# A change to a kernel

A Trainium2 kernel in raw Bass. Each change is traced through the code before it is run; then its result is given, and at the end why.

## The inputs

From the reference program:

~~~python
kernel_name = 'mk_decoder_postln_d2_seqx_r4_0848f8'
~~~

The reference program's inputs, by name, type and shape:

~~~text
x: float32 [4, 512, 256]
ctx_1024: float32 [4, 512, 256]
mask_BxSxS2_ik0: int32 [4, 512, 512]
L0_attn_W_qkv: float32 [256, 3072]
L0_attn_W_out: float32 [1024, 256]
L0_attn_b_out: float32 [256]
L0_xattn_Wq: float32 [256, 256]
L0_xattn_bq: float32 [256]
L0_xattn_Wk: float32 [256, 256]
L0_xattn_bk: float32 [256]
L0_xattn_Wv: float32 [256, 256]
L0_xattn_bv: float32 [256]
L0_xattn_rel_pos_emb: float32 [255, 16]
L0_ffn_gate_w: float32 [8, 256]
L0_ffn_w1: float32 [8, 1024, 256]
L0_ffn_w2: float32 [8, 256, 1024]
L0_ffn_w3: float32 [8, 1024, 256]
L1_attn_norm_w: float32 [4, 256]
L1_attn_W_in: float32 [4, 1024, 256]
L1_attn_conv_w: float32 [4, 512, 4]
L1_attn_conv_b: float32 [4, 512]
L1_attn_W_x: float32 [4, 96, 512]
L1_attn_W_dt: float32 [4, 512, 64]
L1_attn_b_dt: float32 [4, 512]
L1_attn_A_log: float32 [4, 512, 16]
L1_attn_D: float32 [4, 512]
L1_attn_W_out: float32 [4, 256, 512]
L1_xattn_qkv_w: float32 [768, 256]
L1_xattn_qkv_b: float32 [768]
L1_xattn_sa_out_w: float32 [256, 256]
L1_xattn_sa_out_b: float32 [256]
L1_xattn_in_proj_w: float32 [768, 256]
L1_xattn_in_proj_b: float32 [768]
L1_xattn_mha_out_w: float32 [256, 256]
L1_xattn_mha_out_b: float32 [256]
L1_xattn_lin1_w: float32 [1024, 256]
L1_xattn_lin1_b: float32 [1024]
L1_xattn_lin2_w: float32 [256, 1024]
L1_xattn_lin2_b: float32 [256]
L1_xattn_ln1_g: float32 [256]
L1_xattn_ln1_b: float32 [256]
L1_xattn_ln2_g: float32 [256]
L1_xattn_ln2_b: float32 [256]
L1_xattn_ln3_g: float32 [256]
L1_xattn_ln3_b: float32 [256]
L1_ffn_w_gate: float32 [1024, 256]
L1_ffn_w_up: float32 [1024, 256]
L1_ffn_w_down: float32 [256, 1024]
~~~

## The kernel

This version passes the check below. Parts that the changes do not touch are left out, as marked.

~~~python
import math
from contextlib import ExitStack
import concourse.bass as bass
from concourse import mybir
F32 = mybir.dt.float32
BF16 = mybir.dt.bfloat16
I32 = mybir.dt.int32
ALU = mybir.AluOpType
ACT = mybir.ActivationFunctionType
AX = mybir.AxisListType
P = 128
EXPERT = 6144
NT_MOE = 39
CAP = 2048
W_QKV, W_AOUT, W_BQ, W_BK, W_BV = 0, 6144, 8192, 9216, 10240
W_INP, W_VAL, W_SA, W_MHA, W_LIN1, W_LIN2 = 0, 1536, 2048, 2560, 3072, 5120
PJ_A, PJ_BK, PJ_BQ, PJ_EV, PJ_EK, PJ_EQ, PJ_L1, PJ_N = 0, 16, 20, 24, 26, 28, 30, 38
TM_AV, TM_AO, TM_BV, TM_SA, TM_EV, TM_MHA, TM_L2, TM_N = 0, 8, 12, 16, 20, 24, 28, 32
TR_X, TR_C, TR_LNA, TR_LNB, TR_CB, TR_LND, TR_E1, TR_E2, TR_N = 0, 1, 2, 3, 4, 5, 6, 7, 8
LN_D, LN_N = 2, 9
AT_A, AT_B, AT_E, AT_N = 0, 32, 64, 80
OT_A, OT_B, OT_E, OT_N = 0, 8, 12, 14
LAG = 3
class Count:
    def __init__(self, n, p, batches=4):
        self.n, self.p, self.first = n, p, batches * p
    def one(self, b, u):
        return b * self.p + u
    def two(self, b, u):
        return b * (self.n - self.p) + (self.first + u - self.p)
    def __call__(self, b, u):
        return self.one(b, u) if u < self.p else self.two(b, u)
PJ, TM, TR = Count(PJ_N, PJ_EV), Count(TM_N, TM_SA), Count(TR_N, TR_CB)
AT, GT, OT = Count(AT_N, AT_E), Count(AT_N // 4, AT_E // 4), Count(OT_N, OT_E)
class LnCount:
    def __call__(self, b, i):
        return b * 2 + i if i < 2 else b + 8 if i == 2 else b * 6 + (9 + i)
LN = LnCount()
N_LAYER, N_BATCH, N_ITEM, N_STATE, N_STEP = 4, 4, 16, 16, 32
TURNS = ("cv0", "cv1", "cv2", "cv3", "o0", "o1", "xp", "o2", "dt0", "dt1", "dt2", "dt3", "o3",
         "z0", "z1", "z2", "z3", "t0", "t1", "xi0", "xi1", "xi2", "xi3")
O_SLOT = (8, 10, 13, 18)
CONV_SLOT = (9, 11, 15, 17)
EARLY = 26
def turns_of(i):
    return [x for x in TURNS if (x[0] == "o" and 0 < i) or (x[0] in "cdz" and -1 <= i < N_ITEM - 1)
            or (x == "xp" and -1 <= i < N_ITEM - 1) or (x[0] in "tx" and x != "xp" and i + 2 < N_ITEM)]
def turn(i, name):
    return sum(len(turns_of(k)) for k in range(-2, i)) + turns_of(i).index(name)
(R_ABO, R_BBV, R_SAB, R_L1G, R_L1B, R_INBV, R_MHAB, R_L2G, R_L2B, R_LIN2B, R_L3G, R_L3B) = range(12)
C_VB, C_QB, C_KB, C_L1B, C_BQ, C_BK, C_POS, C_N = 0, 2, 4, 6, 14, 18, 22, 26
M_CW, M_CB, M_DTB, M_D, M_NW, M_A, M_N = 0, 16, 20, 24, 28, 30, 94
ARENA = 47116
ROUND = 1.5 * 2.0 ** 23
LN64 = math.log(64.0)
def decoder(nc, d, out):
    B, S, D = d["x"].shape
    T = S // P
    KC = D // P
    NL = 4
    DI = 512
    NS = 16
    F = 1024
    FC = F // P
    NE = 8
    CI = DI // P
    with ExitStack() as ctx:
        def sb(name, shape, dt=F32):
            return ctx.enter_context(nc.sbuf_tensor(name, shape, dt))
        def sem(name):
            return ctx.enter_context(nc.semaphore(name))
        PS = ctx.enter_context(nc.psum_tensor("PS", [P, 8, 512], F32))
# ... lines 73 to 140 left out
        AR = sb("AR", [P, ARENA])
        class Arena:
            def __init__(self, at):
                self.at = at
# ... lines 145 to 162 left out
        def wv(at, kc, n):
            return AR[:, at:at + kc * n].rearrange("p (c n) -> p c n", c=kc)
        ar = Arena(33552)
        X = ar([P, T, D])
        XT = ar([P, KC, S])
        CT = ar([P, KC, S])
        R = ar([P, T, D])
# ... lines 170 to 220 left out
        m_xc = ar([P, CI, 512])
# ... lines 222 to 228 left out
        dgd = ar([P, CI, P])
# ... lines 230 to 295 left out
        sh_ps, sh_ev = sem("sh_ps"), sem("sh_ev")
# ... lines 297 to 301 left out
        d_bb, d_dA, d_bx, d_scan, d_hc, d_y, d_dd, d_yz = (sem("d_bb"), sem("d_dA"), sem("d_bx"), sem("d_scan"),
                                                             sem("d_hc"), sem("d_y"), sem("d_dd"), sem("d_yz"))
# ... lines 304 to 308 left out
        ORDER = (1, 2, 3, 0)
        def head(j, q, per):
            return 2 * j + q if per == 2 else 4 * (j // 2) + j % 2 + 2 * q
        def kmaj(a):
            return a.rearrange("(c p) n -> p c n", p=P)
# ... lines 314 to 322 left out
        def tile128(a, r):
            return a[bass.ds(r, 1)].rearrange("o p n -> p (o n)")
        class Own:
            def __init__(self, eng, s, base, per):
                self.eng, self.s, self.base, self.per, self.n = eng, s, base * per, per, 0
            def mark(self, ins):
                self.n += 1
                ins.then_inc(self.s, 1)
                return self.n
            def wait(self, n=None):
                self.eng.wait_ge(self.s, self.base + (self.n if n is None else n))
            def link(self, ins):
                self.mark(ins)
                self.wait()
            def close(self):
                assert self.n == self.per, (self.s.name, self.n, self.per)
        @block.sync
        def _(sp):
# ... lines 341 to 344 left out
            def load_x(b):
                sp.dma_start(x_in, d["x"][bass.ds(b, 1)].rearrange("o (t p) n -> p (o t) n", p=P)).then_inc(ld_x, 16)
                sp.dma_start(ctx_tok, d["ctx"][bass.ds(b, 1)].rearrange("o (t p) n -> p (o t) n", p=P)).then_inc(ld_x, 16)
# ... lines 348 to 356 left out
            def attention_loads(b, more):
                sp.wait_ge(av, GT.one(b, AT_B // 4))
                sp.dma_start(b_msk, d["mask"][bass.ds(b, 1)].rearrange("o (t p) n -> p (o t) n", p=P)).then_inc(ld_msk, 16)
                if more:
                    sp.wait_ge(tm_ev, TM.one(b, TM_BV))
                    sp.sem_inc(passed, 1)
                    load_x(b + 1)
                sp.wait_ge(ln_out, LN(b, 1) * T + T)
                sp.dma_start(d["x1"][bass.ds(b, 1)].rearrange("o (t p) n -> p (o t) n", p=P), X).then_inc(st_x1, 16)
# ... lines 366 to 370 left out
            def expert_loads(j, k):
                e = sp.value_load(e_list[0:1, bass.ds(j, 1)], min_val=0, max_val=NE - 1)
                sp.dma_start(xw[k], tile128(d["xw"], e)).then_inc(ld_ex[k], 16)
                r = sp.value_load(r_list[0:1, bass.ds(j, 1)], min_val=0, max_val=NE * CAP // P - 1)
                return r
# ... lines 376 to 386 left out
            def weights(l, what):
                if what == "in":
                    sp.dma_start(mWin, kmaj(d["m_win"][l])).then_inc(ld_win, 16)
                if what == "x":
                    sp.dma_start(mWx, kmaj(d["m_wx"][l])).then_inc(ld_wx, 16)
                    sp.dma_start(mWdt, d["m_wdt"][l]).then_inc(ld_wdt, 16)
                if what == "out":
                    sp.dma_start(mWout, kmaj(d["m_wout"][l])).then_inc(ld_wo, 16)
# ... lines 395 to 405 left out
            def c_out(j):
                sp.wait_ge(d_r0, 2 * j + 1)
                sp.dma_start(d["cs"][j % 2], m_r0[112:128, :]).then_inc(st_c, 16)
                sp.wait_ge(st_c, 16 * j + 16)
            def c_spread(j, n):
                if 4 * j + n // 4 > 0:
                    sp.wait_ge(d_hc, 2 * (N_STATE * j + n - 3))
                sp.dma_start(m_cb[:, n % 4, :], d["cs"][j % 2][n:n + 1, :].to_broadcast([P, 512])).then_inc(ld_c[n % 4], 16)
            def e_loads():
                sp.dma_start(winp, kmaj(d["winp"])).then_inc(ld_e, 16)
                sp.dma_start(wval, kmaj(d["wval"])).then_inc(ld_e, 16)
                sp.dma_start(wsa, kmaj(d["wsa"])).then_inc(ld_e, 16)
                sp.dma_start(wmha, kmaj(d["wmha"])).then_inc(ld_e, 16)
                sp.dma_start(wlin1, kmaj(d["wlin1"])).then_inc(ld_e, 16)
                sp.dma_start(wlin2, kmaj(d["wlin2"])).then_inc(ld_e, 16)
            c_out(0)
            for i in range(N_ITEM):
                l, b = i // B, i % B
                for n in range(N_STATE):
                    c_spread(i, n)
                    if n == 14 and (i + 1) % B == B - 1 and l + 1 < NL:
                        sp.wait_ge(sh_ps, turn(i, "z3") + 1)
                        weights(l + 1, "in")
                    if n == 1 and i == N_ITEM - 1:
                        sp.wait_ge(d_delta, 2 * N_ITEM)
                        sp.wait_ge(sh_ps, turn(i - 1, "z3") + 1)
                        e_loads()
                    if n == 11 and i + 1 < N_ITEM:
                        c_out(i + 1)
                    if n == 12 and (i + 1) % B == B - 1 and l + 1 < NL:
                        sp.wait_ge(sh_ps, turn(i, "dt3") + 1)
                        weights(l + 1, "x")
                    if n == 13 and b == 0 and l > 0:
                        sp.wait_ge(sh_ps, turn(i, "o3") + 1)
                        weights(l, "out")
            sp.wait_ge(sh_ev, turn(N_ITEM, "o3") + 1)
            sp.dma_start(c_x, d["x2"][0:1].rearrange("o (t p) n -> p (o t) n", p=P)).then_inc(ld_x2, 16)
            sp.dma_start(ctx_b, d["ctx"][0:1].rearrange("o (t p) n -> p (o t) n", p=P)).then_inc(ld_cb, 16)
            sp.dma_start(rep, d["rep"].rearrange("(o r) n -> o r n", o=1).to_broadcast([P, 12, D])).then_inc(ld_rep, 16)
            def next_loads(b):
                sp.wait_ge(tr_ps, TR.two(b, TR_LND) + 1)
                sp.sem_inc(passed, 1)
                sp.dma_start(c_x, d["x2"][bass.ds(b + 1, 1)].rearrange("o (t p) n -> p (o t) n", p=P)).then_inc(ld_x2, 16)
                sp.dma_start(ctx_b, d["ctx"][bass.ds(b + 1, 1)].rearrange("o (t p) n -> p (o t) n", p=P)).then_inc(ld_cb, 16)
            def store(b):
                sp.wait_ge(ln_out, LN(b, LN_N - 1) * T + T)
                sp.dma_start(out[bass.ds(b, 1)].rearrange("o (t p) n -> p (o t) n", p=P), X).then_inc(st_out, 16)
# ... lines 453 to 458 left out
        def _(pool):
# ... lines 460 to 466 left out
            pool.iota(r_cnt[:], pattern=[[CAP, NE]], base=0, channel_multiplier=0,
                      allow_small_or_imprecise_dtypes=True).then_inc(const_set, 1)
            pool.iota(l_thr[:], pattern=[[P, 16]], base=0, channel_multiplier=0,
                      allow_small_or_imprecise_dtypes=True).then_inc(const_set, 1)
            pool.iota(l_j[:], pattern=[[1, NT_MOE]], base=0, channel_multiplier=0,
                      allow_small_or_imprecise_dtypes=True).then_inc(const_set, 1)
            pool.iota(r_base[:], pattern=[[CAP, NE]], base=0, channel_multiplier=0,
                      allow_small_or_imprecise_dtypes=True).then_inc(const_set, 1)
            pool.iota(pri[:], pattern=[[-1, NE]], base=NE, channel_multiplier=0,
                      allow_small_or_imprecise_dtypes=True).then_inc(const_set, 1)
            pool.memset(from80[:], 1.0).then_inc(const_set, 1)
            pool.memset(from96[:], 1.0).then_inc(const_set, 1)
# ... lines 479 to 497 left out
            def scale(b, at, n, probs):
                s0 = AT(b, at)
                for i in range(n):
                    pool.wait_ge(den_ok, s0 + i + 1)
                    pool.tensor_tensor(probs[:, i % 4], probs[:, i % 4],
                                       rden[:, i % 4, :].rearrange("p (q o) -> p q o", o=1).to_broadcast([P, 2, 512]),
                                       ALU.mult).then_inc(scaled, 1)
# ... lines 505 to 530 left out
            def conv_weights(l, c):
                for k in range(4):
                    at = M_CW + 4 * c + k
                    ins = pool.tensor_scalar(dgc[:, 4 * c + k, :], ident[:], mcol[:, l, at:at + 1], None, ALU.mult)
                ins.then_inc(d_dg, 1)
            def direct_weights(l):
                for c in range(CI):
                    ins = pool.tensor_scalar(dgd[:, c, :], ident[:], mcol[:, l, M_D + c:M_D + c + 1], None, ALU.mult)
                ins.then_inc(d_dd, 1)
            def split(j, k):
                if k == 0:
                    pool.wait_ge(d_r0, 2 * j + 1)
                    pool.tensor_tensor(m_r1, m_r0, m_h1, ALU.subtract).then_inc(d_r1, 1)
                else:
                    pool.wait_ge(d_r0, 2 * j + 2)
                    pool.tensor_tensor(m_r2, m_r1, m_h2, ALU.subtract).then_inc(d_r1, 1)
            def series(j, hf):
                pool.wait_ge(d_w, 2 * j + hf + 1)
                pool.tensor_tensor(m_u[hf], m_u[hf], m_du[j % 2][:, 2 * hf:2 * hf + 2, :], ALU.mult)
            def linear(j, hf):
                h2 = slice(2 * hf, 2 * hf + 2)
                pool.wait_ge(d_lb, 2 * j + hf + 1)
                pool.tensor_tensor(m_dl[j % 2][:, h2, :], m_dl[j % 2][:, h2, :], m_t[:, h2, :], ALU.add).then_inc(d_lin, 1)
            def delta(j, hf):
                h2 = slice(2 * hf, 2 * hf + 2)
                pool.wait_ge(d_lin, 2 * j + hf + 1)
                pool.tensor_tensor(m_dl[j % 2][:, h2, :], m_dl[j % 2][:, h2, :], m_u[hf], ALU.add).then_inc(d_delta, 1)
            def delta_x(j, hf):
                h2 = slice(2 * hf, 2 * hf + 2)
                pool.wait_ge(d_delta, 2 * j + hf + 1)
                pool.tensor_tensor(m_du[j % 2][:, h2, :], m_dl[j % 2][:, h2, :], m_xc[:, h2, :], ALU.mult).then_inc(d_du, 1)
            def start_of(i, w):
                j = i + 1
                if i >= 0 and j % B == B - 1 and j // B + 1 < NL and w in CONV_SLOT:
                    if w == CONV_SLOT[0]:
                        pool.wait_ge(sh_ps, turn(i, "cv3") + 1)
                    conv_weights(j // B + 1, CONV_SLOT.index(w))
                if i >= 0 and i % B == B - 1 and w == 18:
                    pool.wait_ge(d_y, N_STEP * i + 2)
                    direct_weights(i // B + 1)
                if w == 13:
                    split(j, 0)
                if w == 14:
                    split(j, 1)
                if w in (20, 23):
                    series(j, w // 23)
                if w in (21, 25):
                    linear(j, w // 25)
                if w in (22, 26):
                    delta(j, w // 26)
                if w in (28, 30):
                    delta_x(j, w // 2 - 14)
            def weighted(W):
                i, w = W // N_STEP, W % N_STEP
                n = w // 2
                pool.wait_ge(d_scan, W + 1)
                if w % 2 == 0:
                    pool.wait_ge(ld_c[n % 4], 16 * (4 * i + n // 4 + 1))
                if W >= 3:
                    pool.wait_ge(d_y, W - 2)
                pool.tensor_tensor(m_HC[:, W % 3], m_H[:, W % 3, :].rearrange("p (c s) -> p c s", c=2),
                                   m_cb[:, n % 4:n % 4 + 1, :].to_broadcast([P, 2, 512]), ALU.mult).then_inc(d_hc, 1)
            for c in range(CI):
                conv_weights(0, c)
            direct_weights(0)
            for w in range(N_STEP):
                start_of(-1, w)
            for i in range(N_ITEM):
                for w in range(N_STEP):
                    weighted(N_STEP * i + w)
                    if i + 1 < N_ITEM:
                        start_of(i, w)
            with pool.Fori(0, B) as b:
                scale(b, AT_E, 16, e_probs)
        @block.scalar
        def _(act):
# ... lines 607 to 614 left out
            def tr_ev(u, dst, base):
                act.wait_ge(tr_ps, TR(base, u) + 1)
                act.activation(dst, PS[:, 6, :].rearrange("p (t q) -> p t q", q=P)
                               if len(dst.shape) == 3 else PS[:, 6, :], ACT.Copy).then_inc(tr_a, 1)
            def pj(b, u, dst, func=ACT.Copy, scale=1.0, bias=0.0):
                act.wait_ge(pj_ps, PJ(b, u) + 1)
                act.activation(dst, PS[:, u % 4, :], func, bias=bias, scale=scale).then_inc(pj_ev, 1)
            def pj_q(b, u, qT, c, nc, scale, bias):
                act.wait_ge(pj_ps, PJ(b, u) + 1)
                for k in range(2):
                    ins = act.activation(qT[:, k * nc + c, :], PS[:, u % 4, :], ACT.Identity,
                                         bias=bias[:, k, c:c + 1], scale=scale[:, k:k + 1])
                ins.then_inc(pj_ev, 1)
            def ln(b, i):
                act.wait_ge(ln_mv, LN(b, i) + 1)
                act.activation(std[:], mv[:, :, 1], ACT.Sqrt, bias=epsc[:, 0:1]).then_inc(ln_std, 1)
# ... lines 631 to 652 left out
            def project(b, prior=None):
                for u, dst in ((TR_X, XT), (TR_C, CT)):
                    tr_ev(u, dst[:, 0, :], b)
                    act.activation(dst[:, 1, :], PS[:, 7, :], ACT.Copy).then_inc(tr_v, 1)
                for c in range(8):
                    if c == 2 and prior is not None:
                        gate_exp(prior)
                    pj(b, PJ_A + 2 * c, a_qT[:, c, :], scale=0.125)
                    pj(b, PJ_A + 2 * c + 1, a_kT[:, c, :])
            def gate_exp(b):
                act.wait_ge(gate_in, b + 1)
                act.activation(g_t[4][:], g_t[2][:], ACT.Exp)
                act.activation(g_t[5][:], g_t[3][:], ACT.Exp).then_inc(gate_e, 1)
            def attention(b):
                attend(b, AT_A, 32, lambda i, q: PS[:, 2 * (i % 2) + q, :], True, probs, pT)
                for c in range(4):
                    pj(b, PJ_BK + c, b_kT[:, c, :], ACT.Identity, bias=cols[:, C_BK + c:C_BK + c + 1])
                ln(b, 0)
                tr_ev(TR_LNA, XT[:, 0, :], b)
                for c in range(4):
                    pj_q(b, PJ_BQ + c, b_qT, c, 4, qs_b, qb_b)
                attend(b, AT_B, 32, lambda i, q: b_S[:, i % 2, q, :], False, probs, pT)
                ln(b, 1)
                tr_ev(TR_LNB, XT[:, 0, :], b)
# ... lines 677 to 687 left out
            def token_T(j):
                act.wait_ge(x_tp, j + 1)
                act.activation(x_T, PS[:, 4, 0:KC * P].rearrange("p (c q) -> p c q", q=P), ACT.Copy).then_inc(x_tv, 1)
            token_T(0)
            def expert(j, last):
                for hf in range(2):
                    act.wait_ge(x_gu, j * 2 + (hf + 1))
                    act.sem_inc(passed, 1)
                    act.wait_ge(x_hd, j * 2)
                    act.activation(x_sg[:, hf], PS[:, 2 * hf, :].rearrange("p (c q) -> p c q", q=P), ACT.Silu).then_inc(x_si, 1)
                if not last:
                    token_T(j + 1)
            with act.Fori(0, NT_MOE - 1) as j:
                expert(j, False)
            expert(NT_MOE - 1, True)
            own = Own(act, act_own_x, 0, 0)
            of = {}
            def norm_sum(j):
                b = j % B
                if j < B:
                    act.wait_ge(ln_out, LN(b, 2) * T + T)
                else:
                    act.wait_ge(sh_ev, turn(j - 3, "o3") + 1)
                if j > 0:
                    act.wait_ge(sh_ps, turn(j - 3, "t1") + 1)
                for t in range(T):
                    ins = act.activation(m_hn[:, t, :], R_all[:, b, t, :], ACT.Square, accum_out=ss[:, t:t + 1])
                own.link(ins)
                act.activation(rms[:], ss[:], ACT.Sqrt, bias=epsc[:, 0:1], scale=1.0 / D).then_inc(d_ss, 1)
                act.preload_act_table_set("natural_log_exp_and_others")
            def norm(j):
                b = j % B
                act.wait_ge(d_rms, j + 1)
                for t in range(T):
                    act.activation(m_hn[:, t, :], R_all[:, b, t, :], ACT.Copy, scale=rms[:, t:t + 1]).then_inc(d_hn, 1)
            def taken(i, name):
                act.wait_ge(sh_ps, turn(i, name) + 1)
                return PS[:, 7, :]
            def xi_out(i, c):
                src = taken(i, f"xi{c}")
                act.activation(m_xi[:, c, 3:515], src, ACT.Copy).then_inc(sh_ev, 1)
            def opening(i, w):
                j = i + 2
                if w == 22:
                    norm_sum(j)
                if w == 25:
                    norm(j)
                if w in (27, 28):
                    c = w - 27
                    src = taken(i, f"t{c}")
                    at = M_NW + c
                    act.activation(m_hT[:, c, :], src, ACT.Copy, scale=mcol[:, j // B, at:at + 1]).then_inc(sh_ev, 1)
                if 29 <= w < 32:
                    xi_out(i, w - 29)
            def last_xi(i):
                xi_out(i, 3)
            def start_of(i, w):
                j = i + 1
                l = j // B
                if w == 0:
                    last_xi(i - 1)
                if w in (2, 4, 6, 8):
                    c = w // 2 - 1
                    src = taken(i, f"cv{c}")
                    act.activation(m_xc[:, c, :], src, ACT.Identity, bias=mcol[:, l, M_CB + c:M_CB + c + 1]).then_inc(sh_ev, 1)
                if w == 13:
                    if j > 0:
                        act.wait_ge(st_c, 16 * j)
                    src = taken(i, "xp")
                    act.activation(m_r0, src, ACT.Copy)
                    act.activation(m_h1, src, ACT.Copy, scale=from80[:, 0:1]).then_inc(d_r0, 1)
                    act.wait_ge(d_r0, 2 * j + 1)
                    act.sem_inc(sh_ev, 1)
                if w == 14:
                    act.wait_ge(d_r1, 2 * j + 1)
                    act.activation(m_h2, m_r1, ACT.Copy, scale=from96[:, 0:1]).then_inc(d_r0, 1)
                if w == 15 and j > 0:
                    act.wait_ge(d_delta, 2 * j)
                if 15 <= w < 19:
                    c = w - 15
                    src = taken(i, f"dt{c}")
                    bias = mcol[:, l, M_DTB + c:M_DTB + c + 1]
                    act.activation(m_t[:, c, :], src, ACT.Abs, bias=bias)
                    act.activation(m_dl[j % 2][:, c, :], src, ACT.Relu, bias=bias).then_inc(sh_ev, 1)
                if w == 15:
                    act.wait_ge(d_r1, 2 * j + 2)
                    act.activation(m_bc[j % 2], m_r2, ACT.Copy).then_inc(d_bc, 1)
                for hf in range(2):
                    h2 = slice(2 * hf, 2 * hf + 2)
                    t2, ts2, u2 = m_t[:, h2, :], m_du[j % 2][:, h2, :], m_u[hf]
                    if w == 19 + 2 * hf:
                        own.wait(of[j, hf, 1])
                        act.activation(t2, t2, ACT.Relu, bias=n_ln0[:, 0:1]).then_inc(d_lb, 1)
                        act.activation(u2, u2, ACT.Identity, bias=sq_c[:, 0:1]).then_inc(d_w, 1)
                    if w == 16 + 2 * hf:
                        act.wait_ge(sh_ev, turn(i, f"dt{2 * hf + 1}") + 1)
                        act.activation(ts2, t2, ACT.Exp, scale=-1.0).then_inc(d_t, 1)
                        of[j, hf, 0] = own.mark(act.activation(t2, t2, ACT.Relu, scale=-1.0, bias=pl64[:, 0:1]))
                    if w == 17 + 2 * hf:
                        own.wait(of[j, hf, 0])
                        own.mark(act.activation(t2, t2, ACT.Exp, bias=nl64[:, 0:1]))
                    if w == 18 + 2 * hf:
                        own.wait()
                        act.activation(t2, t2, ACT.Ln, bias=1.0)
                        act.wait_ge(d_min, 2 * j + hf + 1)
                        of[j, hf, 1] = own.mark(act.activation(u2, ts2, ACT.Square, scale=1.0 / math.sqrt(3.0), bias=sq_b[:, 0:1]))
                if 20 <= w < 24:
                    c = w - 20
                    src = taken(i, f"z{c}")
                    act.activation(m_sz[j % 2][:, c, :], src, ACT.Copy).then_inc(sh_ev, 1)
            def silus(i):
                if i + 1 < N_ITEM:
                    act.wait_ge(sh_ev, turn(i, "cv3") + 1)
                    act.activation(m_xc, m_xc, ACT.Silu).then_inc(d_xc, 1)
                if i >= 0:
                    act.wait_ge(sh_ev, turn(i - 1, "z3") + 1)
                    act.activation(m_sz[i % 2], m_sz[i % 2], ACT.Silu).then_inc(d_sz, 1)
                act.preload_act_table_set("natural_log_exp_and_others")
            def decay(W):
                i, w = W // N_STEP, W % N_STEP
                n, hf = w // 2, w % 2
                if w < 2:
                    act.wait_ge(d_delta, 2 * i + hf + 1)
                if W >= 4:
                    act.wait_ge(d_scan, W - 3)
                for c in range(2):
                    cc = 2 * hf + c
                    at = M_A + cc * NS + n
                    ins = act.activation(m_dA[:, W % 4, c, 1:512], m_dl[i % 2][:, cc, 1:512], ACT.Exp,
                                         scale=mcol[:, i // B, at:at + 1])
                ins.then_inc(d_dA, 1)
            act.preload_act_table_set("natural_log_exp_and_others")
            ln(0, 2)
            for w in range(22, N_STEP):
                opening(-2, w)
            for w in range(N_STEP):
                start_of(-1, w)
                if w == 2:
                    ln(1, 2)
                if w == 6:
                    ln(2, 2)
                if w == 7:
                    ln(3, 2)
                if w == 8:
                    silus(-1)
                opening(-1, w)
# ... lines 834 to 836 left out
            for i in range(N_ITEM):
                for w in range(N_STEP):
                    W = N_STEP * i + w
                    if i + 1 < N_ITEM:
                        start_of(i, w)
                    if W + 3 < N_STEP * N_ITEM:
                        decay(W + 3)
                    if w == 8:
                        silus(i)
                    if i + 2 < N_ITEM:
                        opening(i, w)
            with act.Fori(0, B) as b:
# ... lines 849 to 857 left out
                for c in range(KC):
                    pj_q(b, PJ_EQ + c, s_qT, c, KC, qs_e, qb_e)
                attend(b, AT_E, 16, lambda i, q: PS[:, 2 * (i % 2) + q, :], False, e_probs, e_pT)
                ln(b, 5)
                tr_ev(TR_E2, XT[:, 0, :], b)
# ... lines 863 to 881 left out
        def _(pe):
            pe.wait_ge(const_set, 22)
            pe.wait_ge(dve_set, 1)
            def tr(b, u, src, c0=0, ln=None):
                if u:
                    pe.wait_ge(tr_a, TR(b, u))
                    pe.wait_ge(tr_v, TR(b, u))
                for t in range(T):
                    if ln is not None:
                        pe.wait_ge(ln_out, LN(b, ln) * T + t + 1)
                    for c in range(KC):
                        ins = pe.transpose(PS[:, 6 + c, t * P:(t + 1) * P], src[:, t, (c0 + c) * P:(c0 + c + 1) * P], ident[:])
                ins.then_inc(tr_ps, 1)
            def pj(b, u, w, xT, c, kc=KC, p0=0):
                if u - p0 >= 4:
                    pe.wait_ge(pj_ev, PJ(b, u) - 3)
                for k in range(kc):
                    ins = pe.matmul(PS[:, u % 4, :], w[:, k, c * P:(c + 1) * P], xT[:, k, :],
                                    start=k == 0, stop=k == kc - 1)
                ins.then_inc(pj_ps, 1)
            def tm(b, u, xT, t, w, kc=KC, n0=0, n=D):
                if u >= 2:
                    pe.wait_ge(tm_ev, TM(b, u) - 1)
                for k in range(kc):
                    ins = pe.matmul(PS[:, 4 + u % 2, 0:n], xT[:, k, t * P:(t + 1) * P], w[:, k, n0:n0 + n],
                                    start=k == 0, stop=k == kc - 1)
                ins.then_inc(tm_ps, 1)
            def attend(b, at, n, qT, kT, V, per, ot, probs, pT, between=None):
                s0, g0, o0 = AT(b, at), GT(b, at // 4), OT(b, ot)
                wide = 64 if per == 2 else 32
                for i in range(n + LAG + 4):
# ... lines 913 to 938 left out
                    if x >= 0:
                        j, c = x // 4, x % 4
                        bank = j if per == 2 else j // 2
                        if c == 0:
                            pe.wait_ge(pt_a, s0 + 4 * j + 4)
                            pe.wait_ge(pt_v, s0 + 4 * j + 4)
                            if bank >= 2:
                                pe.wait_ge(o_sb, o0 + bank - 1)
                        for q in range(2):
                            h = head(j, q, per)
# ... lines 949 to 954 left out
            def rank(b):
                pe.wait_ge(top_ok, b + 1)
                pe.matmul(PS[:, 5, 0:T * NE], upper[:], g_t[6][:].rearrange("p t e -> p (t e)"), start=True, stop=True)
                pe.matmul(PS[:, 5, T * NE:2 * T * NE], ones[:], g_t[6][:].rearrange("p t e -> p (t e)"),
                          start=True, stop=True).then_inc(rank_ps, 1)
            def project(b, prior=None):
                pe.wait_ge(ld_x, (b + 1) * 32)
# ... lines 962 to 980 left out
                def keys():
                    for c in range(4):
                        pj(b, PJ_BK + c, wbk, CT, c)
# ... lines 984 to 1014 left out
            pe.wait_ge(wred_ok, 1)
            pe.matmul(PS[:, 0, 0:3], ones[:], wred[:, 0:3], start=True, stop=True).then_inc(wmean_ps, 1)
            def token_T(j, jj, k):
                pe.wait_ge(ld_tok[k], jj * 16 + 16)
                for c in range(KC):
                    ins = pe.transpose(PS[:, 4, c * P:(c + 1) * P], x_tok[:, k, c * P:(c + 1) * P], ident[:])
                ins.then_inc(x_tp, 1)
# ... lines 1022 to 1045 left out
            with pe.Fori(0, NT_MOE // 3 - 1) as j:
                for k in range(3):
                    expert(j, k, False)
            for k in range(3):
                expert(NT_MOE // 3 - 1, k, k == 2)
            pe.wait_ge(x_ev, NT_MOE)
            def free(i, name):
                if turn(i, name):
                    pe.wait_ge(sh_ev, turn(i, name))
                return PS[:, 7, :]
            def project_in(c, bank):
                for k in range(KC):
                    ins = pe.matmul(bank, mWin[:, k, c * P:(c + 1) * P], m_hT[:, k, :], start=k == 0, stop=k == KC - 1)
                return ins
            def opening(i, w):
                j = i + 2
                if w in (26, 27):
                    bank = free(i, f"t{w - 26}")
                    for t in range(T):
                        if w == 26:
                            pe.wait_ge(d_hn, j * T + t + 1)
                        ins = pe.transpose(bank[:, t * P:(t + 1) * P], m_hn[:, t, (w - 26) * P:(w - 25) * P], ident[:])
                    ins.then_inc(sh_ps, 1)
                if 28 <= w < 32:
                    bank = free(i, f"xi{w - 28}")
                    pe.wait_ge(ld_win, (j // B + 1) * 16)
                    project_in(w - 28, bank).then_inc(sh_ps, 1)
            def start_of(i, w):
                j = i + 1
                l = j // B
                if w < 8:
                    c, half = w // 2, w % 2
                    bank = PS[:, 7, :]
                    if half == 0:
                        bank = free(i, f"cv{c}")
                        pe.wait_ge(d_dg, l * CI + c + 1)
                    for k in (2 * half, 2 * half + 1):
                        ins = pe.matmul(bank, dgc[:, 4 * c + k, :], m_xi[:, c, k:k + 512], start=k == 0, stop=k == 3)
                    if half:
                        ins.then_inc(sh_ps, 1)
                if w in (11, 12):
                    bank = PS[:, 7, :]
                    if w == 11:
                        bank = free(i, "xp")
                        pe.wait_ge(d_xc, j + 1)
                        pe.wait_ge(ld_wx, (l + 1) * 16)
                    for c in (2 * w - 22, 2 * w - 21):
                        ins = pe.matmul(bank, mWx[:, c, :], m_xc[:, c, :], start=c == 0, stop=c == CI - 1)
                    if w == 12:
                        ins.then_inc(sh_ps, 1)
                if 14 <= w < 18:
                    c = w - 14
                    bank = free(i, f"dt{c}")
                    pe.wait_ge(ld_wdt, (l + 1) * 16)
                    pe.matmul(bank, mWdt[:, c * P:(c + 1) * P], m_r0[0:64, :], start=True, stop=True).then_inc(sh_ps, 1)
                if 19 <= w < 23:
                    bank = free(i, f"z{w - 19}")
                    project_in(CI + w - 19, bank).then_inc(sh_ps, 1)
            def end_of(i, w):
                if w in O_SLOT:
                    t = O_SLOT.index(w)
                    bank = free(i, f"o{t}")
                    if t == 0:
                        pe.wait_ge(d_yz, 4 * i)
                        pe.wait_ge(ld_wo, ((i - 1) // B + 1) * 16)
                    for c in range(CI):
                        ins = pe.matmul(bank[:, 0:D], m_sz[(i - 1) % 2][:, c, t * P:(t + 1) * P], mWout[:, c, :],
                                        start=c == 0, stop=c == CI - 1)
                    ins.then_inc(sh_ps, 1)
            def spread(N):
                i, n = N // NS, N % NS
                if N:
                    pe.wait_ge(d_bx, 2 * N)
                if n == 0:
                    pe.wait_ge(d_bc, i + 1)
                pe.matmul(PS[:, 6, :], sel[64:128, n:n + 1].to_broadcast([64, P]), m_bc[i % 2][64:128, :],
                          start=True, stop=True).then_inc(d_bb, 1)
            def add_up(W):
                i, w = W // N_STEP, W % N_STEP
                n, hf = w // 2, w % 2
                if n == 0:
                    pe.wait_ge(d_dd, i // B + 1)
                    if i:
                        pe.wait_ge(d_yz, 4 * i - 2 + 2 * hf)
                    for c in (2 * hf, 2 * hf + 1):
                        pe.matmul(PS[:, c, :], dgd[:, c, :], m_xc[:, c, :], start=True, stop=False)
                pe.wait_ge(d_hc, W + 1)
                for c in range(2):
                    ins = pe.matmul(PS[:, 2 * hf + c, :], ident[:], m_HC[:, W % 3, c, :], start=False, stop=n == NS - 1)
                ins.then_inc(d_y, 1)
            for w in range(EARLY, N_STEP):
                opening(-2, w)
            for w in range(N_STEP):
                start_of(-1, w)
                opening(-1, w)
            spread(0)
            for i in range(N_ITEM):
                for w in range(N_STEP):
                    W = N_STEP * i + w
                    if w % 2 and W + 1 < N_STEP * N_ITEM:
                        spread((W + 1) // 2)
                    if W:
                        add_up(W - 1)
                    if i + 1 < N_ITEM:
                        start_of(i, w)
                    if i > 0:
                        end_of(i, w)
                    if i + 2 < N_ITEM:
                        opening(i, w)
            add_up(N_STEP * N_ITEM - 1)
            for w in O_SLOT:
                end_of(N_ITEM, w)
            pe.wait_ge(sh_ev, turn(N_ITEM, "o3") + 1)
            with pe.Fori(0, B) as b:
                pe.wait_ge(ld_cb, (b + 1) * 16)
                pe.wait_ge(f_acc, b * T)
                pe.sem_inc(passed, 1)
                tr(b, TR_CB, ctx_b)
                pe.wait_ge(tr_a, TR.two(b, TR_LND))
                pe.wait_ge(tr_v, TR.two(b, TR_LND))
                tr(b, TR_LND, X, ln=3)
                pe.wait_ge(tr_a, TR.two(b, TR_E1))
# ... lines 1168 to 1226 left out
        def _(v):
# ... lines 1228 to 1246 left out
            def settle():
                v.sem_inc(passed, 1)
            def bc(row, t=T):
                return rep[:, row:row + 1, :].to_broadcast([P, t, D])
            def tr_ev(b, u, dst):
                v.wait_ge(tr_ps, TR(b, u) + 1)
                v.tensor_copy(dst, PS[:, 7, :]).then_inc(tr_v, 1)
            def tm_wait(b, u):
                v.wait_ge(tm_ps, TM(b, u) + 1)
                return PS[:, 4 + u % 2, :]
            def ln(b, i, own, buf, g=None, beta=None):
                for t in range(T):
                    ins = v.bn_stats(bst[:, t, :], buf[:, t, :])
                own.link(ins)
                settle()
                for t in range(T):
                    ins = v.bn_aggr(mv[:, t, :], bst[:, t, :])
                ins.then_inc(ln_mv, 1)
                v.wait_ge(ln_std, LN(b, i) + 1)
                own.link(v.reciprocal(rstd[:], std[:]))
                if g is None:
                    for t in range(T):
                        v.tensor_scalar(buf[:, t, :], buf[:, t, :], mv[:, t, 0:1], rstd[:, t:t + 1],
                                        ALU.subtract, ALU.mult).then_inc(ln_out, 1)
                else:
                    for t in range(T):
                        ins = v.scalar_tensor_tensor(out=buf[:, t, :], in0=buf[:, t, :], scalar=mv[:, t, 0:1],
                                                     in1=rep[:, g, :], op0=ALU.subtract, op1=ALU.mult)
                    own.link(ins)
                    for t in range(T):
                        v.scalar_tensor_tensor(out=buf[:, t, :], in0=buf[:, t, :], scalar=rstd[:, t:t + 1],
                                               in1=rep[:, beta, :], op0=ALU.mult, op1=ALU.add).then_inc(ln_out, 1)
                v.wait_ge(ln_out, LN(b, i) * T + T)
            def attend(b, at, n, own, per, ot, zero_key, out_T, masked, pT):
                s0, g0 = AT(b, at), GT(b, at // 4)
                for i in range(n + LAG + 5):
                    s = s0 + i
                    if i < n:
# ... lines 1285 to 1299 left out
                        else:
                            v.tensor_reduce(nm[:, i % 4, :], PS[:, 2 * (i % 2):2 * (i % 2) + 2, :], AX.X, ALU.max,
                                            negate=True).then_inc(smax, 1)
                    k = i - LAG
                    if 0 <= k < n:
# ... lines 1305 to 1326 left out
            def values(b):
                for t in range(T):
                    for j in range(2):
                        src = tm_wait(b, TM_AV + 2 * t + j)
                        v.tensor_copy(a_V[:, t, j * 512:(j + 1) * 512], src).then_inc(tm_ev, 1)
# ... lines 1332 to 1362 left out
                def e8(a):
                    return a[:].rearrange("p (t o) -> p t o", o=1).to_broadcast([P, T, NE])
# ... lines 1365 to 1369 left out
                def top(s, m, pm, hot):
                    own.link(v.tensor_reduce(m[:], s, AX.X, ALU.max))
                    own.link(tt(hot, s, e8(m), ALU.is_equal))
                    own.link(tt(hot, hot, prib, ALU.mult))
                    own.link(v.tensor_reduce(pm[:], hot, AX.X, ALU.max))
                    own.link(tt(hot, hot, e8(pm), ALU.is_equal))
# ... lines 1376 to 1391 left out
                def mult(dd, m, ex, r):
                    own.link(tt(s3, tmp, e8(m), ALU.max))
                    own.link(v.scalar_tensor_tensor(out=s3, in0=s3, scalar=-0.02, in1=dd, op0=ALU.mult, op1=ALU.is_le))
                    own.link(tt(ex, ex, s3, ALU.mult))
                    own.link(v.tensor_reduce(r[:], ex, AX.X, ALU.add))
                    own.link(v.reciprocal(r[:], r[:]))
# ... lines 1398 to 1431 left out
            def over_tiles(a):
                return a[:, 0:NE - 1].rearrange("p (o e) -> p o e", o=1).to_broadcast([P, NT_MOE, NE - 1])
# ... lines 1434 to 1443 left out
            def per_pair(a):
                return a.rearrange("p (o e) -> p o e", o=1).to_broadcast([P, B * 2 * T, NE - 1])
# ... lines 1446 to 1469 left out
            def expert(jj, k):
                j = jj * 3 + k
                for hf in range(2):
                    v.wait_ge(x_si, j * 2 + (hf + 1))
                    v.sem_inc(passed, 1)
                    v.tensor_tensor(x_h[:, 4 * hf:4 * hf + 4, :], PS[:, 2 * hf + 1, :].rearrange("p (c q) -> p c q", q=P),
                                    x_sg[:, hf], ALU.mult).then_inc(x_hd, 1)
                v.wait_ge(x_o, j + 1)
                v.sem_inc(passed, 1)
                v.wait_ge(st_y[k], jj * 16)
                v.tensor_copy(x_y[:, k, :], PS[:, 5 + k, 0:D]).then_inc(x_ev, 1)
# ... lines 1481 to 1487 left out
            def inverse(j):
                v.wait_ge(d_ss, j + 1)
                v.reciprocal(rms[:], rms[:]).then_inc(d_rms, 1)
# ... lines 1491 to 1504 left out
            own.link(v.memset(m_dA[:, :, :, 0:1], 0.0))
            def capped(j, hf):
                ts = m_du[j % 2][:, 2 * hf:2 * hf + 2, :]
                v.wait_ge(d_t, 2 * j + hf + 1)
                v.tensor_scalar(ts, ts, 1.0 / 64.0, None, ALU.min).then_inc(d_min, 1)
            def step(W):
                i, w = W // N_STEP, W % N_STEP
                n, hf = w // 2, w % 2
                if w < 2:
                    v.wait_ge(d_du, 2 * i + hf + 1)
                if hf == 0:
                    v.wait_ge(d_bb, i * NS + n + 1)
                if W:
                    v.wait_ge(d_scan, W)
                v.tensor_tensor(PS[:, 4:6, :], m_du[i % 2][:, 2 * hf:2 * hf + 2, :],
                                PS[:, 6:7, :].to_broadcast([P, 2, 512]), ALU.mult).then_inc(d_bx, 1)
                v.wait_ge(d_bx, W + 1)
                v.wait_ge(d_dA, W + 1)
                if W >= 3:
                    v.wait_ge(d_hc, W - 2)
                v.tensor_tensor_scan(m_H[:, W % 3, :], m_dA[:, W % 4].rearrange("p c s -> p (c s)"),
                                     PS[:, 4:6, :].rearrange("p c s -> p (c s)"), 0.0,
                                     ALU.mult, ALU.add).then_inc(d_scan, 1)
            def gated(i, hf):
                if hf == 0:
                    v.wait_ge(d_sz, i + 1)
                v.wait_ge(d_y, N_STEP * (i + 1) - 1 + hf)
                for c in (2 * hf, 2 * hf + 1):
                    v.tensor_tensor(m_sz[i % 2][:, c, :], PS[:, c, :], m_sz[i % 2][:, c, :], ALU.mult).then_inc(d_yz, 1)
            def residual(i, t):
                v.wait_ge(sh_ps, turn(i, f"o{t}") + 1)
                r = R_all[:, (i - 1) % B, t, :]
                v.tensor_tensor(r, PS[:, 7, 0:D], r, ALU.add).then_inc(sh_ev, 1)
            for hf in range(2):
                capped(0, hf)
            inverse(1)
            for i in range(N_ITEM):
                for w in range(N_STEP):
                    step(N_STEP * i + w)
                    if i > 0 and w < 2:
                        gated(i - 1, w)
                    if i > 0 and w - 1 in O_SLOT:
                        residual(i, O_SLOT.index(w - 1))
                    if i + 1 < N_ITEM and w in (17, 19):
                        capped(i + 1, w // 2 - 8)
                    if w == 23 and i + 2 < N_ITEM:
                        inverse(i + 2)
            for hf in range(2):
                gated(N_ITEM - 1, hf)
            for t in range(T):
                residual(N_ITEM, t)
            v.wait_ge(ld_rep, 16)
            with v.Fori(0, B) as b:
                own = Own(v, dve_own_e, b, OWN_B)
                tr_ev(b, TR_CB, CT[:, 1, :])
                v.wait_ge(st_out, b * 16)
                v.sem_inc(passed, 1)
                v.wait_ge(ld_x2, (b + 1) * 16)
# ... lines 1563 to 1575 left out
                tr_ev(b, TR_E1, XT[:, 1, :])
                attend(b, AT_E, 16, own, 4, OT_E, False, s_oT, False, e_pT)
                for t in range(T):
                    src = tm_wait(b, TM_MHA + t)
# ... lines 1580 to 1591 left out
                ln(b, 7, own, X)
                own.link(v.tensor_reduce(fq[:, :, 0:1], X, AX.X, ALU.max, apply_absolute_value=True))
                own.link(v.tensor_scalar(fq[:, :, 0], fq[:, :, 0], 1e-5, 1.0 / 127.0, ALU.max, ALU.mult))
                own.link(v.reciprocal(fq[:, :, 1], fq[:, :, 0]))
# ... lines 1596 to 1604 left out
                for t in range(T + 1):
                    if t < T:
# ... lines 1607 to 1611 left out
                        v.wait_ge(f_hd, b * 8 + 2 * t + 2)
                        own.link(v.tensor_reduce(fq[:, t, 4:5], f_h[:, t, :], AX.X, ALU.max, apply_absolute_value=True))
                        own.link(v.tensor_scalar(fq[:, t, 4:5], fq[:, t, 4:5], 1e-5, 1.0 / 127.0, ALU.max, ALU.mult))
                        own.link(v.reciprocal(fq[:, t, 5:6], fq[:, t, 4:5]))
# ... lines 1616 to 1626 left out
OWN_A = 142
OWN_M = 26
OWN_B = 46
def kernel(**a):
# ... lines 1631 to 1634 left out
    def t(n):
        return np.ascontiguousarray(np.swapaxes(g[n], -1, -2))
    def strips(v, rows):
        o = np.zeros((*v.shape[:-1], 16, 32), v.dtype)
        o[..., :16] = v.reshape(*v.shape[:-1], 16, 16)
        return np.ascontiguousarray(o.reshape(*v.shape[:-1], 512))
    def packed(v):
        return v.reshape(8, -1, 128, v.shape[2]).transpose(0, 2, 1, 3).reshape(8, 128, -1)
    def pcol(v):
        return v.reshape(-1, 128).T
# ... lines 1645 to 1649 left out
    pos = np.tile(g["L0_xattn_rel_pos_emb"][127], 16)
    cols = np.concatenate([pcol(g[L1 + "qkv_b"][512:768]), pcol(inb[0:256]), pcol(inb[256:512]), pcol(g[L1 + "lin1_b"]),
                           pcol(strips(g["L0_xattn_bq"], 1)), pcol(strips(g["L0_xattn_bk"], 1)), pcol(strips(pos, 1))], 1)
    M = "L1_attn_"
    def mvec(v, k):
        return v.reshape(4, -1, 128, k).transpose(0, 2, 1, 3).reshape(4, 128, -1)
# ... lines 1656 to 1673 left out
    for name, v in arrays.items():
        v = np.ascontiguousarray(v)
        feeds["in_" + name] = v
        d[name] = nc.dram_tensor("in_" + name, v.shape, mybir.dt.from_np(v.dtype), kind="ExternalInput").ap()
    for name, shape in (("xs", (8 * CAP // P, P, 256)), ("ys", (NT_MOE, P, 256)), ("x1", g["x"].shape),
                        ("x2", g["x"].shape), ("cs", (2, 16, 512))):
        d[name] = nc.dram_tensor("mid_" + name, shape, F32, kind="Internal").ap()
    out = nc.dram_tensor("out_0", g["x"].shape, F32, kind="ExternalOutput").ap()
# ... lines 1682 to 1685 left out
~~~

## The check

Each version is built for the chip and then run in the instruction-level simulator with its race detector on. The run must end, and the outputs must be finite and agree with the reference within bounds. A version can fail by a data race, a semaphore race, a deadlock, NaN or inf, wrong values, a read of memory that it has not written, or a refusal by the build. The simulator fills memory that was never written with NaN and refuses most reads of bytes that still belong to an earlier tile.

## Change 1, to the kernel above

~~~diff
--- before.py
+++ after.py
@@ -41,6 +41,7 @@
          "z0", "z1", "z2", "z3", "t0", "t1", "xi0", "xi1", "xi2", "xi3")
 O_SLOT = (8, 10, 13, 18)
 CONV_SLOT = (9, 11, 15, 17)
+Z_SLOT = (20, 21, 23, 24)
 EARLY = 26
 def turns_of(i):
     return [x for x in TURNS if (x[0] == "o" and 0 < i) or (x[0] in "cdz" and -1 <= i < N_ITEM - 1)
@@ -572,12 +573,12 @@
                     split(j, 0)
                 if w == 14:
                     split(j, 1)
-                if w in (20, 23):
-                    series(j, w // 23)
+                if w in (20, 24):
+                    series(j, w // 24)
                 if w in (21, 25):
                     linear(j, w // 25)
-                if w in (22, 26):
-                    delta(j, w // 26)
+                if w in (22, 27):
+                    delta(j, w // 27)
                 if w in (28, 30):
                     delta_x(j, w // 2 - 14)
             def weighted(W):
@@ -728,7 +729,7 @@
                 act.activation(m_xi[:, c, 3:515], src, ACT.Copy).then_inc(sh_ev, 1)
             def opening(i, w):
                 j = i + 2
-                if w == 22:
+                if w == 11:
                     norm_sum(j)
                 if w == 25:
                     norm(j)
@@ -775,24 +776,24 @@
                 for hf in range(2):
                     h2 = slice(2 * hf, 2 * hf + 2)
                     t2, ts2, u2 = m_t[:, h2, :], m_du[j % 2][:, h2, :], m_u[hf]
-                    if w == 19 + 2 * hf:
+                    if w == 19 + 3 * hf:
                         own.wait(of[j, hf, 1])
                         act.activation(t2, t2, ACT.Relu, bias=n_ln0[:, 0:1]).then_inc(d_lb, 1)
                         act.activation(u2, u2, ACT.Identity, bias=sq_c[:, 0:1]).then_inc(d_w, 1)
-                    if w == 16 + 2 * hf:
+                    if w == 16 + 3 * hf:
                         act.wait_ge(sh_ev, turn(i, f"dt{2 * hf + 1}") + 1)
                         act.activation(ts2, t2, ACT.Exp, scale=-1.0).then_inc(d_t, 1)
                         of[j, hf, 0] = own.mark(act.activation(t2, t2, ACT.Relu, scale=-1.0, bias=pl64[:, 0:1]))
-                    if w == 17 + 2 * hf:
+                    if w == 17 + 3 * hf:
                         own.wait(of[j, hf, 0])
                         own.mark(act.activation(t2, t2, ACT.Exp, bias=nl64[:, 0:1]))
-                    if w == 18 + 2 * hf:
+                    if w == 18 + 3 * hf:
                         own.wait()
                         act.activation(t2, t2, ACT.Ln, bias=1.0)
                         act.wait_ge(d_min, 2 * j + hf + 1)
                         of[j, hf, 1] = own.mark(act.activation(u2, ts2, ACT.Square, scale=1.0 / math.sqrt(3.0), bias=sq_b[:, 0:1]))
-                if 20 <= w < 24:
-                    c = w - 20
+                if w - 1 in Z_SLOT:
+                    c = Z_SLOT.index(w - 1)
                     src = taken(i, f"z{c}")
                     act.activation(m_sz[j % 2][:, c, :], src, ACT.Copy).then_inc(sh_ev, 1)
             def silus(i):
@@ -818,7 +819,7 @@
                 ins.then_inc(d_dA, 1)
             act.preload_act_table_set("natural_log_exp_and_others")
             ln(0, 2)
-            for w in range(22, N_STEP):
+            for w in range(11, N_STEP):
                 opening(-2, w)
             for w in range(N_STEP):
                 start_of(-1, w)
@@ -1098,9 +1099,10 @@
                     bank = free(i, f"dt{c}")
                     pe.wait_ge(ld_wdt, (l + 1) * 16)
                     pe.matmul(bank, mWdt[:, c * P:(c + 1) * P], m_r0[0:64, :], start=True, stop=True).then_inc(sh_ps, 1)
-                if 19 <= w < 23:
-                    bank = free(i, f"z{w - 19}")
-                    project_in(CI + w - 19, bank).then_inc(sh_ps, 1)
+                if w in Z_SLOT:
+                    c = Z_SLOT.index(w)
+                    bank = free(i, f"z{c}")
+                    project_in(CI + c, bank).then_inc(sh_ps, 1)
             def end_of(i, w):
                 if w in O_SLOT:
                     t = O_SLOT.index(w)
@@ -1120,15 +1122,15 @@
                     pe.wait_ge(d_bc, i + 1)
                 pe.matmul(PS[:, 6, :], sel[64:128, n:n + 1].to_broadcast([64, P]), m_bc[i % 2][64:128, :],
                           start=True, stop=True).then_inc(d_bb, 1)
+            def direct(i, hf):
+                pe.wait_ge(d_dd, i // B + 1)
+                if i:
+                    pe.wait_ge(d_yz, 4 * i - 2 + 2 * hf)
+                for c in (2 * hf, 2 * hf + 1):
+                    pe.matmul(PS[:, c, :], dgd[:, c, :], m_xc[:, c, :], start=True, stop=False)
             def add_up(W):
                 i, w = W // N_STEP, W % N_STEP
                 n, hf = w // 2, w % 2
-                if n == 0:
-                    pe.wait_ge(d_dd, i // B + 1)
-                    if i:
-                        pe.wait_ge(d_yz, 4 * i - 2 + 2 * hf)
-                    for c in (2 * hf, 2 * hf + 1):
-                        pe.matmul(PS[:, c, :], dgd[:, c, :], m_xc[:, c, :], start=True, stop=False)
                 pe.wait_ge(d_hc, W + 1)
                 for c in range(2):
                     ins = pe.matmul(PS[:, 2 * hf + c, :], ident[:], m_HC[:, W % 3, c, :], start=False, stop=n == NS - 1)
@@ -1144,15 +1146,18 @@
                     W = N_STEP * i + w
                     if w % 2 and W + 1 < N_STEP * N_ITEM:
                         spread((W + 1) // 2)
-                    if W:
-                        add_up(W - 1)
+                    if W >= 2:
+                        add_up(W - 2)
+                    if 1 <= w < 3:
+                        direct(i, w - 1)
                     if i + 1 < N_ITEM:
                         start_of(i, w)
                     if i > 0:
                         end_of(i, w)
                     if i + 2 < N_ITEM:
                         opening(i, w)
-            add_up(N_STEP * N_ITEM - 1)
+            for W in range(N_STEP * N_ITEM - 2, N_STEP * N_ITEM):
+                add_up(W)
             for w in O_SLOT:
                 end_of(N_ITEM, w)
             pe.wait_ge(sh_ev, turn(N_ITEM, "o3") + 1)
@@ -1545,9 +1550,9 @@
                         gated(i - 1, w)
                     if i > 0 and w - 1 in O_SLOT:
                         residual(i, O_SLOT.index(w - 1))
-                    if i + 1 < N_ITEM and w in (17, 19):
-                        capped(i + 1, w // 2 - 8)
-                    if w == 23 and i + 2 < N_ITEM:
+                    if i + 1 < N_ITEM and w in (17, 20):
+                        capped(i + 1, w // 20)
+                    if w == 13 and i + 2 < N_ITEM:
                         inverse(i + 2)
             for hf in range(2):
                 gated(N_ITEM - 1, hf)
~~~

### Trace

1. Hunks in order.
- `Z_SLOT = (20, 21, 23, 24)`: new PE slots for z0..z3 in bank 7.
- Pool: `series` hf 1 moves 23→24, `delta` hf 1 moves 26→27 (m_u, m_dl, d_delta).
- ACT `opening`: `norm_sum` moves 22→11 (m_hn, ss, rms, R_all, d_ss).
- ACT delta chain: hf 1 uses slots 19..22 instead of 18..21 (m_t, m_du, m_u, d_t, d_w, d_lb, own marks).
- ACT z eviction moves to 21, 22, 24, 25 (m_sz, sh_ev).
- ACT prologue starts at 11.
- PE z matmuls follow Z_SLOT.
- PE `direct` is split from `add_up` (banks 0-3, dgd, m_xc, d_dd, d_yz). `add_up` lags two, with two calls at the tail (d_y).
- DVE: `capped` hf 1 moves 19→20, `inverse` moves 23→13.

2. Does bank 7's turn order still match TURNS? PE slots give cv 0-7, o0 8, o1 10, xp 11-12, o2 13, dt 14-17, o3 18, z 20, 21, 23, 24, t 26-27, xi 28-31. TURNS lists the same order. Each producer waits in `free` for `sh_ev` at its turn. Each eviction waits `sh_ps ... + 1`, one slot later on ACT (on DVE for the o turns), so z3 leaves at 25 and t0 at 27. A single chain orders the increments from ACT and DVE.

3. z operands. z reads m_hT of item i+1; ACT overwrites m_hT at w=27 only after `sh_ps` for t0, which PE issues at 26 after z3 and which completes in order. The m_sz[j%2] that z0 fills was last read by end_of(i) at slot 18, before z0's matmul at 20. Sync reloads mWin after `turn(i, "z3") + 1`, so it follows the later slot.

4. Can sync's z3 wait now starve the C rows? It stands after c_spread(i,14). PE at w=24 adds W-2, that is w=22, n=11, whose row is already loaded. Only n=15 comes later, needed by weighted at w=30. No cycle.

5. Pool expressions: 20//24=0, 24//24=1; 22//27=0, 27//27=1. The order is series0, linear0, delta0, series1, linear1, delta1, delta_x 28 and 30. `delta` waits d_lin 2j+hf+1, whose linear is issued after series; each core touches its own partitions.

Does delta1 at 27 block ACT? decay for the next item's w=1 runs at ACT slot 30 and waits d_delta 2j+2. Pool at 27 needs d_scan 28, hence decay 27 from ACT slot 24, and d_y 25 from add_up(24) at PE slot 26. That PE slot needs d_hn from ACT slot 25. All lie before 30.

6. ACT chain, hf 1. At w=18 dt3 is evicted; at w=19 the wait is `sh_ev` dt3+1, which closes the read after Abs and Relu. In slot 19 hf 0 first waits of[j,0,1] (marked at 18), then hf 1 marks its Relu. Slot 20 waits of[j,1,0], slot 21 waits the Exp mark, and slot 22 waits the Square mark, after the in-place Ln on the same queue. Dictionary keys are filled before every use. norm_sum's `own.link` at 11 adds one mark before the chain, and counts stay monotone on one engine.

7. d_min: ACT 18 needs capped hf 0 at DVE 17 (d_t from ACT 16). ACT 21 needs capped hf 1 at DVE 20 (d_t from ACT 19); 17//20=0 and 20//20=1. DVE step 20 needs decay from ACT 17. No circle. In the prologue DVE runs both capped(0,·), then inverse(1); ACT posts d_t at 16 and 19 before norm(1) waits d_rms at 25.

8. Early norm_sum: is R_all ready? For j=4, i=2, the wait is turn(1,"o3")+1; residual(1) updates item 0, the very row read. Concurrent residual(2) touches index 1. For j=15, i=13: the wait is for residual(12), which updates item 11, index 3. j=1..3 wait ln_out; ACT's ln(1,2), ln(2,2), ln(3,2) precede their norm_sum.

m_hn's previous readers are closed by `turn(j - 3, "t1") + 1`. rms was last read by norm(j-1) on ACT at the previous w=25, after its d_rms wait. inverse at DVE 13 needs ACT 11, which needs only decay and scans up to that point and the former o3. Whether m_hn shares arena bytes with another buffer stands in left-out lines; no overlap is shown.

9. PE accumulation, first trips. i=0: w=1 direct(0,0) on banks 0-1; w=2 add_up(0), then direct(0,1) on banks 2-3; w=3 add_up(1). Every start=True comes before its half's first addition.

Boundary at i=1: w=0 add_up(30), giving d_y 31, which gated(0,0) awaits. w=1: spread(17) waits d_bx 34, add_up(31), then direct(1,0) waits d_yz 2. w=2: add_up(32), direct(1,1) waits d_yz 4. w=3: add_up(33).

Could w=1 deadlock? DVE step(33) follows gated(0,0), which needs only d_y 31 from w=0, and needs d_hc 31 from weighted(30). gated(0,1) then takes d_y 32 from add_up(31). It closes.

10. Does the extra lag clash with three m_HC slots? weighted(W) waits d_y W-2, thus add_up(W-3). PE at slot W has issued up to add_up(W-2). spread at odd W waits step(W), which needs weighted(W-3), which needs add_up(W-6). Middle trip W=101: add_up(95), issued at slot 97. Tail: W=511 issues add_up(509), then 510 and 511 follow; gated(15,·) awaits 511 and 512.

11. m_xc: direct(i,0) reads columns 0-1 at w=1 before that slot's start_of posts cv0, so ACT's overwrite at w=2 follows. direct(i,1) at w=2 precedes cv2, posted at w=5. dgd: Pool waits d_y 32i+2, posted by add_up(32i+1) at w=3, after direct(i,1); PE matmuls complete in program order, as the Trainium skill's TensorE page states.

12. Bank sharing: direct on banks 0-1 follows d_yz 4i-2, so gated's reads are finished; banks 2-3 follow d_yz 4i. gated(i-1,0) on banks 0-1 overlaps only add_up on 2-3. The Trainium skill's PSUM page makes different banks safe, and first_mm clears only the bank it writes.

13. No fault was found. The riskiest access is direct's start=True into banks still being evacuated, closed by `pe.wait_ge(d_yz, 4 * i - 2 + 2 * hf)`; next is the earlier norm_sum write to m_hn, closed by the t1 wait, apart from the unseen arena layout. The forecast is that the version passes.

Verdict before the run: it passes the check (chance of passing: 88 in 100).

### Result

The version passed the check. It also gave the right result on a Trainium2 chip.

## Why change 1 passed

A near version failed with a data race:

~~~text
RaceCondition: Single-core race (core 0)
WRITE(AR) without proper synchronization with prior op READ(AR) which is PE instruction #5430, but this WRITE is only synchronized with PE instructions through #5429.
Prior Instruction I-11832 :  PE Matmult wait:S[d_dd]>=1 out=[dt.float32@PS_set:[[4096, 128], [1, 512]]] in=[dt.float32@AR_set+24076:[[47116, 128], [1, 512]], dt.float32@AR_set+46604:[[47116, 128], [1, 128]]] start_tensor_calc=True stop_tensor_calc=False tile_size=(128, 128) tile_position=(0, 0) 
[cut]
~~~

From that version to this one:

~~~diff
--- before.py
+++ after.py
@@ -1123,13 +1123,13 @@
                 pe.matmul(PS[:, 6, :], sel[64:128, n:n + 1].to_broadcast([64, P]), m_bc[i % 2][64:128, :],
                           start=True, stop=True).then_inc(d_bb, 1)
+            def direct(i, hf):
+                pe.wait_ge(d_dd, i // B + 1)
+                if i:
+                    pe.wait_ge(d_yz, 4 * i - 2 + 2 * hf)
+                for c in (2 * hf, 2 * hf + 1):
+                    pe.matmul(PS[:, c, :], dgd[:, c, :], m_xc[:, c, :], start=True, stop=False)
             def add_up(W):
                 i, w = W // N_STEP, W % N_STEP
                 n, hf = w // 2, w % 2
-                if n == 0:
-                    pe.wait_ge(d_dd, i // B + 1)
-                    if i:
-                        pe.wait_ge(d_yz, 4 * i - 2 + 2 * hf)
-                    for c in (2 * hf, 2 * hf + 1):
-                        pe.matmul(PS[:, c, :], dgd[:, c, :], m_xc[:, c, :], start=True, stop=False)
                 pe.wait_ge(d_hc, W + 1)
                 for c in range(2):
@@ -1149,4 +1149,6 @@
                     if W >= 2:
                         add_up(W - 2)
+                    if 1 <= w < 3:
+                        direct(i, w - 1)
                     if i + 1 < N_ITEM:
                         start_of(i, w)
@@ -1545,6 +1547,6 @@
                 for w in range(N_STEP):
                     step(N_STEP * i + w)
-                    if i > 0 and 1 <= w < 3:
-                        gated(i - 1, w - 1)
+                    if i > 0 and w < 2:
+                        gated(i - 1, w)
                     if i > 0 and w - 1 in O_SLOT:
                         residual(i, O_SLOT.index(w - 1))
~~~

The easiest break is `m_xc`. Lagging `add_up` by two would carry the first direct matmul, the one for c=0, past the increment that frees its operand. ACT overwrites `m_xc[:, c, :]` after `taken(i, f"cv{c}")`; PE posts cv0 at the end of `start_of` at w=1. Here `direct(i, 0)` is called at w=1 before `start_of(i, w)`, and `direct(i, 1)` at w=2, before cv2 is posted at w=5. PE matmuls complete in program order (the Trainium skill's TensorE page), so a wait for cv0 or cv2 also covers those reads.

The near version kept the direct matmuls in `add_up` under `if n == 0`. With `add_up(W - 2)`, half 0 ran at w=2, just after cv0's increment. The message fits: a PE Matmult waiting on `d_dd`, start True and stop False, is #5430, while the write is ordered only through #5429. #5430 is the direct matmul for c=0: only the direct matmuls wait on `d_dd`, and its output starts at bank 0. Likely #5429 is cv0's last matmul and the write ACT's eviction of cv0; the message is cut before naming the write. Half 1, at w=3, still preceded cv2. The rule comes from the code and the message: a wait covers only instructions up to the one that increments.

Moving `gated` to `w < 2` supplies d_yz earlier. By the code this is timing.

The trace in hindsight. Step 11 decided it: it placed `direct(i,0)` before cv0's increment, the order the near version lacked. Step 13 ranked the d_yz wait as riskiest instead.

Step 8 says ACT 11 "needs only decay and scans up to that point and the former o3"; `norm_sum` also waits `turn(j - 3, "t1") + 1`, and ACT passes the cv and `silus` waits earlier in the item. All are met earlier, so no cycle follows.

Step 9 says gated(0,0) "needs only d_y 31"; `gated` with hf 0 also waits `d_sz`, which `silus(0)` posts from ACT's w=8 of item 0, so that wait is met earlier too.

Step 10 runs spread's wait through weighted(W-3); `step(W)` posts d_bx before its own d_hc wait, so by this chain spread needs only weighted(W-4) and add_up(W-7). On this chain the step asked for more than the code does, and its conclusion stands.

Step 12 says gated(i-1,0) "overlaps only add_up on 2-3"; inside the loop it is cv0's first two matmuls in bank 7, issued at w=0 after add_up, that may overlap: the next add_up, on 2-3, stands behind spread's d_bx wait, and step(32i+1) posts that after gated(i-1,0). Those banks are disjoint, so the conclusion stands.

The result settles step 8's doubt about left-out arena lines for this build.

To carry over. When matmuls are delayed on PE, check each operand they read against the increment that lets another engine overwrite it: the read must be issued no later than the matmul carrying that increment.
